# A change to a kernel

A Trainium2 kernel in raw Bass. Each change is traced through the code before it is run; then its result is given, and at the end why.

## The inputs

From the reference program:

~~~python
kernel_name = 'mk_cond_resid_d1_seqx_r2_bb4d94'
~~~

The reference program's inputs, by name, type and shape:

~~~text
x: float32 [64, 128, 512]
fside_16xSxS_0: float32 [16, 128, 128]
cond_64: float32 [64, 64]
mask_BxS_bk0: bool [64, 128]
L0_cond_g_in: float32 [512]
L0_cond_null_attn_bias: float32 [16]
L0_cond_Wq: float32 [512, 1024]
L0_cond_Wkv: float32 [512, 128]
L0_cond_Wo: float32 [1024, 512]
L0_cond_g_out: float32 [512]
~~~

## The kernel

This version passes the check below. Parts that the changes do not touch are left out, as marked.

~~~python
from contextlib import ExitStack
import concourse.bass as bass
from concourse import mybir
F32 = mybir.dt.float32
F32R = mybir.dt.float32r
U8 = mybir.dt.uint8
ALU = mybir.AluOpType
ACT = mybir.ActivationFunctionType
P = 128
B, N, DIM = 64, 128, 512
H, DH = 16, 64
INNER = H * DH
EPS = 1e-5
SCALE = DH ** -0.5
MASKED = 1e38
KT = DIM // P
WP = 4
KX = 2
XT = KT // KX
BY_PE = 2
OT = INNER // P
GB = 2
TOK = GB * N
GROUPS = B // GB
HC = 4
HALF = N // 2
BLK = 32
BOT, TOP = 2 * N, 2 * HALF
WIDE = N + HALF
CB = H // HC
CG = GB * CB
PAIRS = GROUPS // 2
CP = 2 * CG
QT = INNER // P
WBLOCKS = (BOT + TOP) // BLK
PLAN = {"pv": 6, "heads": 6, "out": 7, "stats": 8, "norm": 8, "add": 10}
LAG_T = 2
FRONT = {
# ... lines 39 to 45 left out
PARTS = [("kv", 0)] + [("q", i) for i in range(QT)]
USE = {part: j for j, part in enumerate(PARTS)}
USES = len(PARTS)
WARM = 30
STEP_HEADS, STEP_KV, STEP_STATS, STEP_TURN, STEP_XH, STEP_V, STEP_XN, STEP_XL, STEP_MASK = 2, 2, 3, 3, 3, 3, 5, 7, 7
ITEMS = (
    [(1, 0), (1, 1), (1, 2), (0, 0)],
    [(1, 0), (1, 1), (1, 2), (1, 3), (0, 0), (0, 1)],
)
def attention_block(nc, x, attn_bias, null_kv, mask, g_in, null_bias, wq, wkv, wo, g_out, out):
# ... lines 56 to 58 left out
    with ExitStack() as ctx:
        def sb(name, shape, dt=F32):
            return ctx.enter_context(nc.sbuf_tensor(name, shape, dt))
        def psum(name, shape):
            return ctx.enter_context(nc.psum_tensor(name, shape, F32))
        def sem(name):
            return ctx.enter_context(nc.semaphore(name))
        small = sb("small", [P, 64])
        columns = iter(range(64))
        def cols(width, rows=P):
            first = [next(columns) for _ in range(width)][0]
            return small[0:rows, first:first + width]
        ident = sb("ident", [P, P])
        wq_hi, wq_lo = sb("wq_hi", [P, KT, INNER], F32R), sb("wq_lo", [P, KT, INNER], F32R)
        wkv_hi, wkv_lo = sb("wkv_hi", [P, KT, 2 * DH], F32R), sb("wkv_lo", [P, KT, 2 * DH], F32R)
        wo_hi, wo_lo = sb("wo_hi", [P, OT, DIM], F32R), sb("wo_lo", [P, OT, DIM], F32R)
        w_raw = sb("w_raw", [P, WP, KT * INNER // WP])
        bias_c = sb("bias_c", [P, CB, BOT + TOP])
        nb_row = sb("nb_row", [P, CB, 2])
        gin_col = cols(KT)
        gout_row = sb("gout_row", [P, DIM])
        nk_col = cols(1, rows=DH)
# ... lines 81 to 85 left out
        eps_col = cols(2)
# ... lines 87 to 96 left out
        xn = sb("xn", [P, GB, DIM])
        x_split = sb("x_split", [P, GB, N // BLK, P])
        x_turned = sb("x_turned", [P, KT, TOK])
        xt_hi, xt_lo = sb("xt_hi", [P, 2, KT, TOK], F32R), sb("xt_lo", [P, 2, KT, TOK], F32R)
# ... lines 101 to 118 left out
        y_shift = cols(2)
# ... lines 120 to 122 left out
        ps_s = [psum(f"ps_s{e}", [P, 512]) for e in range(2)]
        ps_pv = [psum(f"ps_pv{g}", [P, DIM]) for g in range(4)]
        ps_proj = [psum(f"ps_proj{i}", [P, 512]) for i in range(2)]
        ps_o = ps_pv[0]
        LAST = PAIRS - 1
        N_LAST, B_LAST, F_LAST = CP * LAST + CG, B - GB, GROUPS - 1
        o_of, ps_o_of = {}, {B - 3: ps_proj[0], B - 2: ps_proj[1], B - 1: ps_s[0]}
        ld_cols, ld_rows = sem("ld_cols"), sem("ld_rows")
        ld_wkv = sem("ld_wkv")
        ld_gout = sem("ld_gout")
        ld_wq, ld_wo = [sem(f"ld_wq{i}") for i in range(WP)], [sem(f"ld_wo{i}") for i in range(WP)]
        ld_bias = sem("ld_bias")
# ... lines 135 to 139 left out
        stored = [sem(f"stored{i}") for i in range(2)]
        ident_zero, ident_made = sem("ident_zero"), sem("ident_made")
        causal_zero, causal_made = sem("causal_zero"), sem("causal_made")
        filled = sem("filled")
        waits_taken = sem("waits_taken")
        wkv_hi_made, wkv_lo_made = sem("wkv_hi_made"), sem("wkv_lo_made")
        wq_hi_made, wq_lo_made, wo_hi_made = sem("wq_hi_made"), sem("wq_lo_made"), sem("wo_hi_made")
        wo_lo_by_dve, wo_lo_by_pool = sem("wo_lo_by_dve"), sem("wo_lo_by_pool")
        shifts_made = sem("shifts_made")
        bias_shifted, bias_made = sem("bias_shifted"), sem("bias_made")
# ... lines 150 to 152 left out
        xn_made = sem("xn_made")
        x_turned_made = sem("x_turned_made")
        proj_done = sem("proj_done")
        xt_hi_made, xt_lo_made = sem("xt_hi_made"), sem("xt_lo_made")
        k_made, v_raw_made, v_made = sem("k_made"), sem("v_raw_made"), sem("v_made")
        q_made = sem("q_made")
# ... lines 159 to 165 left out
            sem("y_stat_made"), sem("y_mv_made"), sem("y_var_made"), sem("y_rstd_made"), sem("y_shift_made"))
        y_nrm_made, y_g_made, y_out_made = sem("y_nrm_made"), sem("y_g_made"), sem("y_out_made")
        last_g_made, last_out_made = sem("last_g_made"), sem("last_out_made")
        COL_LOADS, ROW_LOADS, BIAS_LOADS, V_LOADS = 4, 2, 8, 8
        SPLITS = (N // BLK) * (P // BLK)
        wkv_raw = y_nrm[:, 0]
        def wq_piece(w, i):
            return w[:, :, INNER // WP * i:INNER // WP * (i + 1)]
        def wo_piece(w, i):
            return w[:, OT // WP * i:OT // WP * (i + 1)]
        def raw_piece(i, k):
            return w_raw[:, i].rearrange("p (k n) -> p k n", k=k)
        def wait(eng, s, value):
            if isinstance(value, int) and value <= 0:
                return
            eng.wait_ge(s, value)
        def apart(eng):
            eng.sem_inc(waits_taken, 1)
        def run_pairs(eng, body):
            body(0, True, False)
            with eng.Fori(1, PAIRS - 1) as p:
                body(p, False, False)
            body(PAIRS - 1, False, True)
        def run_pairs_ahead(eng, body):
            body(0, True, True, False)
            with eng.Fori(1, PAIRS - 2) as p:
                body(p, False, True, False)
            body(PAIRS - 2, False, False, False)
            body(PAIRS - 1, False, False, True)
        def three_ahead(p, t, loads, last):
            if t // CG and loads:
                yield 2 * p + 4, p + 2, 0
            elif not (t // CG or last):
                yield 2 * p + 3, p + 1, 1
        def bot_top(row):
            return row[:, 0:BOT].rearrange("p (e n) -> p e n", e=2), row[:, BOT:].rearrange("p (e n) -> p e n", e=2)
        def steps(first, last):
            return range(CG if first else 0, CG if last else CP)
        def live(t, lag, first, last):
            return not (first and t < lag) and t - lag < CP
        def due(what, p, t, first, last):
            for back in range(-3, 4):
                if 4 * back + PLAN[what] == t and not (first and back < 0):
                    yield 2 * GB * p + back, back
        def of_tile(ps):
            return ps[:, 0:2 * N].rearrange("p (c l q) -> p c l q", c=CB, l=2)
        def outs_before_heads(batch):
            return batch - 1 if isinstance(batch, int) and batch >= B_LAST else batch
        def place_of(o, g):
            return o[:, g // 2].rearrange("p c (l h q) -> p c l h q", l=2, h=2)[:, :, :, g % 2]
        def as_heads(xt):
            return xt[:, 0].rearrange("p k (c n) -> p (k c) n", c=2).rearrange("p (u c) n -> p u c n", u=2)
        o_of[B - 2] = as_heads(xt_hi), as_heads(xt_lo)
        def heads_of(batch):
            return o_of.get(batch, (o_hi, o_lo)) if isinstance(batch, int) else (o_hi, o_lo)
        def out_bank(batch):
            return ps_o_of.get(batch, ps_o) if isinstance(batch, int) else ps_o
        def bank_of(slot, kind, i):
            return ps_proj[(slot + (i if kind == "x" else USE[kind, i])) % 2]
        def proj_count(f, kind, i):
            before = USES * f + XT * (min(f, BY_PE - 1) + 1 if isinstance(f, int) else BY_PE)
            return before - XT + i + 1 if kind == "x" else before + USE[kind, i] + 1
        def halves_of(f, slot, i, from_pe):
            k = slice(KX * i, KX * (i + 1))
            if from_pe:
                turned = bank_of(slot, "x", i)[:]
            else:
                turned = x_turned[:, k].rearrange("p k n -> p (k n)")
            return turned, *(xt[:, slot, k].rearrange("p k n -> p (k n)") for xt in (xt_hi, xt_lo))
        def front_parts(p, t, first, last):
            if t >= CP:
                return
            for kind, i, ahead in FRONT.get(t % CG, ()):
                if last and t // CG + ahead == 2:
                    continue
                yield 2 * p + t // CG + ahead, (t // CG + ahead) % 2, kind, i
        block = ctx.enter_context(nc.Block())
        @block.sync
        def _(sp):
            def load_x(q, k):
                sp.dma_start(x_in[:, k], x_pairs[q, :, GB * k:GB * (k + 1), :]).then_inc(ld_x[k], 16)
            def load_mask(q, k):
                sp.dma_start(mask_u8[:, k].rearrange("p b n -> p (b n)"),
                             mask_pairs[q, TOK * k:TOK * (k + 1)].partition_broadcast(P)).then_inc(ld_mask[k], 16)
            def load_x_and_mask(q, k):
                sp.wait_ge(xn_made, GB * (2 * q + k - 1))
                apart(sp)
                sp.wait_ge(mask_made, 2 * q + k - 1)
                apart(sp)
                load_x(q, k)
                load_mask(q, k)
            def load_res(q, i):
                sp.dma_start(x_res[:, i % GB], x_pairs[q, :, i, :]).then_inc(ld_res[i % GB], 16)
# ... lines 259 to 288 left out
            load_x(0, 0)
            sp.dma_start(wkv_raw.rearrange("p (k n) -> p k n", k=KT),
                         wkv.rearrange("(k p) n -> p k n", p=P)).then_inc(ld_wkv, 16)
            for i in range(WP):
                sp.dma_start(raw_piece(i, KT), wq_piece(wq.rearrange("(k p) n -> p k n", p=P), i)).then_inc(ld_wq[i], 16)
            by_head = attn_bias.rearrange("(c u e) i j -> u e i c j", u=2, e=2)
            for u in range(2):
                up = slice(HALF * u, HALF * (u + 1))
                for e in range(2):
                    sp.dma_start(bias_c[up, :, N * e:N * (e + 1)], by_head[u, e, HALF:N]).then_inc(ld_bias, 16)
                    sp.dma_start(bias_c[up, :, BOT + HALF * e:BOT + HALF * (e + 1)],
                                 by_head[u, e, 0:HALF, :, 0:HALF]).then_inc(ld_bias, 16)
            load_x(0, 1)
            load_mask(0, 1)
            def load_wo(i):
                sp.wait_ge(wq_lo_made, KT * (i + 1))
                sp.dma_start(raw_piece(i, OT // WP),
                             wo_piece(wo.rearrange("(k p) n -> p k n", p=P), i)).then_inc(ld_wo[i], 16)
# ... lines 307 to 346 left out
        def _(pe):
            def scores(p, t):
                m, slot, b = CP // 2 * p + t // 2, t // CG, t // CB % GB
                wait(pe, s_read, 4 * m)
                if t // CB % GB == 0:
                    wait(pe, q_made, QT * (2 * p + t // CG) + HC // 2 * (t % CB) + 4)
                    if t % CB == 0:
                        wait(pe, k_made, 2 * (2 * p + t // CG) + 2)
                apart(pe)
                for s, late in ((0, 1), (1, 1), (0, 0), (1, 0)):
                    from_ = N * b + HALF * late
                    for e in range(2):
                        rows = slice(DH * e, DH * (e + 1))
                        scored = ps_s[e][:, WIDE * s:WIDE * s + N] if late else ps_s[e][:, WIDE * s + N:WIDE * (s + 1)]
                        for u in range(2):
                            mm = pe.matmul(scored[HALF * u:HALF * (u + 1)],
                                           q_sb[rows, slot, t % CB + s, u, from_:from_ + HALF],
                                           keys[rows, slot, b, 0:N if late else HALF],
                                           start=(s == 0 and late == 1), stop=(s == 1 and late == 0))
                            if s == 1 and not late:
                                mm.then_inc(s_done, 1)
# ... lines 368 to 389 left out
            def project_out_half(batch, u):
# ... lines 391 to 396 left out
                if u == 1:
                    mm.then_inc(o_done, 1)
            def project_out(batch):
                for u in range(2):
                    project_out_half(batch, u)
            def project(ps, slot, w_hi, w_lo, cols):
                todo = [(k, w, xt) for k in range(KT) for w, xt in ((w_hi, xt_hi), (w_lo, xt_hi), (w_hi, xt_lo))]
                for j, (k, w, xt) in enumerate(todo):
                    mm = pe.matmul(ps[:, 0:TOK], w[:, k, cols], xt[:, slot, k], start=(j == 0), stop=(j == len(todo) - 1))
                return mm
            def front(f, slot, kind, i):
                ps = bank_of(slot, kind, i)
                by_pe = isinstance(f, int) and f < BY_PE
                if kind == "x":
                    wait(pe, q_made, QT * f - XT + i + 1)
                    if i == 0:
                        wait(pe, xn_made, GB * (f + 1))
                    for j in range(KX * GB):
                        k, b = KX * i + j // GB, j % GB
                        mm = pe.transpose(ps[:, N * j:N * (j + 1)], xn[:, b, P * k:P * (k + 1)], ident[:])
                elif kind == "kv":
                    if isinstance(f, int) and f == 0:
                        pe.wait_ge(wkv_lo_made, KT)
                    if not by_pe:
                        wait(pe, q_made, QT * f - 1)
                    wait(pe, xt_lo_made, XT * (f + 1))
                    mm = project(ps, slot, wkv_hi, wkv_lo, slice(0, 2 * DH))
                else:
                    if i == 0 and not by_pe:
                        wait(pe, q_made, QT * f)
                    elif i == 1:
                        wait(pe, v_raw_made, f + 1)
                    elif i > 1:
                        wait(pe, q_made, QT * f + i - 1)
                    if isinstance(f, int) and f == 0:
                        wait(pe, wq_lo_made, KT * (i * WP // QT + 1))
                    mm = project(ps, slot, wq_hi, wq_lo, slice(P * i, P * (i + 1)))
                mm.then_inc(proj_done, 1)
            def first_group():
                pe.wait_ge(ident_made, 1)
                for _ in range(WARM):
                    pe.transpose(ps_s[0][:, 0:P], ident[:], ident[:])
                for i in range(XT):
                    front(0, 0, "x", i)
                front(0, 0, "kv", 0)
                for i in range(4):
                    front(0, 0, "q", i)
                scores(0, 0)
                for i in range(4, QT):
                    front(0, 0, "q", i)
                scores(0, 2)
                for i in range(XT):
                    front(1, 1, "x", i)
                front(1, 1, "kv", 0)
                front(1, 1, "q", 0)
                scores(0, 4)
                front(1, 1, "q", 1)
                front(1, 1, "q", 2)
                scores(0, 6)
                front(1, 1, "q", 3)
                front(1, 1, "q", 4)
                values(0, 0, 0)
                front(1, 1, "q", 5)
                pe.wait_ge(wo_lo_by_dve, WP // 2)
                pe.wait_ge(wo_lo_by_pool, WP // 2)
                project_out(0)
# ... lines 463 to 495 left out
        def _(dve):
            def logits(n, t):
                s = t % 2
                wait(dve, bias_b_made, n + 1)
                wait(dve, s_done, 2 * (n - s) + 4)
                wait(dve, exp_made, n - 1)
                apart(dve)
                for i, (bias, out_) in enumerate(zip(bot_top(bias_b[:, s]), (logit_bot[:, s], logit_top[:, s]))):
                    keys_ = bias.shape[2]
                    for e in range(2):
                        from_ = WIDE * s + N * i
                        ins = nc.vector.tensor_tensor_reduce(
                            out_[:, e, 0:keys_], ps_s[e][:, from_:from_ + keys_], bias[:, e], -1.0, 0.0,
                            ALU.add, ALU.min, neg_max[:, s, 2 * i + e:2 * i + e + 1])
                    ins.then_inc(s_read, 1)
            def inverse(n, t):
                s = t % 2
                wait(dve, exp_made, n + 1)
                wait(dve, nrm_made, n - 1)
                nc.vector.reciprocal(w_inv[:, s], w_sum[:, s]).then_inc(inv_made, 1)
            def transposed(n, batch, t):
                s, c, par = t % 2, t % CB, t // CB % 2
                wait(dve, nrm_made, n + 1)
                if c == 0:
                    wait(dve, pv_done, 8 * (batch - 1))
                nc.vector.transpose(wt[:, par, :, c], w_nrm[:, s]).then_inc(wt_made, 1)
# ... lines 522 to 528 left out
            def out_stats(batch, back):
                b = back % GB
                wait(dve, o_done, batch + 1)
                wait(dve, y_mv_made, batch)
                nc.vector.bn_stats(y_stats[:, b], out_bank(batch)[:]).then_inc(y_stat_made, 1)
            def out_mean_var(batch, back):
                b = back % GB
                wait(dve, y_stat_made, batch + 1)
                apart(dve)
                nc.vector.bn_aggr(y_mv[:, b], y_stats[:, b]).then_inc(y_mv_made, 1)
            def x_stats_of(q, k):
                f = 2 * q + k
                wait(dve, ld_x[k], 16 * q + 16)
                for b in range(GB):
                    wait(dve, x_mv_made, GB * f + b - 1)
                    nc.vector.bn_stats(x_stats[:, b], x_in[:, k, b]).then_inc(x_stat_made, 1)
            def x_mean_var_of(f):
                wait(dve, x_shift_made, f)
                for b in range(GB):
                    wait(dve, x_stat_made, GB * f + b + 1)
                    apart(dve)
                    nc.vector.bn_aggr(x_mv[:, b], x_stats[:, b]).then_inc(x_mv_made, 1)
            def turned(f):
                wait(dve, ld_split, 16 * SPLITS * (f - BY_PE + 1))
                wait(dve, xt_lo_made, XT * f)
                nc.vector.transpose(x_turned[:].rearrange("p k (a j) -> p a k j", j=BLK),
                                    x_split[:].rearrange("p b a (k i) -> p (b a) k i", i=BLK)).then_inc(x_turned_made, 1)
            def x_low(f, slot, i, from_pe):
                x_raw, hi, lo = halves_of(f, slot, i, from_pe)
                wait(dve, xt_hi_made, XT * f + i + 1)
                nc.vector.tensor_tensor(lo, x_raw, hi.bitcast(F32), ALU.subtract).then_inc(xt_lo_made, 1)
            def mask_of(f, k):
                wait(dve, ld_mask[k], 8 * (f - k) + 16)
                wait(dve, bias_b_made, CG * (f - 1))
                nc.vector.tensor_scalar(mask_add[:, k], mask_u8[:, k], MASKED, -MASKED, ALU.mult,
                                        ALU.add).then_inc(mask_made, 1)
            def spread_v_of(f, slot):
                wait(dve, ld_v, 16 * V_LOADS * (f + 1))
                wait(dve, pv_done, 8 * (2 * f - 2))
                nc.vector.transpose(v32[:, slot].rearrange("p b j (a d) -> p a (b j) d", a=2),
                                    v_rep[:].rearrange("p a (j k) -> p a j k", k=BLK)).then_inc(v_made, 1)
            def front(f, slot, kind, i):
                if kind == "x":
                    x_low(f, slot, i, True)
                elif kind == "q":
                    wait(dve, proj_done, proj_count(f, kind, i))
                    nc.vector.tensor_copy(q_sb[:, slot, i // 2, i % 2], bank_of(slot, kind, i)[:, 0:TOK]).then_inc(q_made, 1)
            nc.vector.memset(eps_col[:], EPS)
            nc.vector.memset(pow_col[:], -0.5)
            nc.vector.memset(minus_one[:], -1.0)
            nc.vector.memset(logit_bot[:, :, :, N:N + 1], 0.0)
            nc.vector.memset(logit_top[:, :, :, HALF:HALF + 1], 0.0).then_inc(filled, 1)
            x_stats_of(0, 0)
            x_mean_var_of(0)
            dve.wait_ge(ld_cols, 16 * COL_LOADS)
            dve.wait_ge(wkv_hi_made, KT)
            for k in range(KT):
                nc.vector.scalar_tensor_tensor(
                    out=wkv_lo[:, k], in0=wkv_raw[:, 2 * DH * k:2 * DH * (k + 1)], scalar=gin_col[:, k:k + 1],
                    in1=wkv_hi[:, k].bitcast(F32), op0=ALU.mult, op1=ALU.subtract).then_inc(wkv_lo_made, 1)
            nc.vector.tensor_scalar(k_shift[:], nk_col[:], -SCALE, None, ALU.mult).then_inc(shifts_made, 1)
            nc.vector.tensor_scalar(v_shift[:], nv_col[:], -1.0, None, ALU.mult).then_inc(shifts_made, 1)
            mask_of(0, 0)
            def wq_low(i):
                dve.wait_ge(wq_hi_made, KT * (i + 1))
                for k in range(KT):
                    nc.vector.scalar_tensor_tensor(
                        out=wq_piece(wq_lo, i)[:, k], in0=raw_piece(i, KT)[:, k], scalar=gin_col[:, k:k + 1],
                        in1=wq_piece(wq_hi, i)[:, k].bitcast(F32), op0=ALU.mult,
                        op1=ALU.subtract).then_inc(wq_lo_made, 1)
            def wo_low(i):
                dve.wait_ge(wo_hi_made, i + 1)
                nc.vector.tensor_tensor(wo_piece(wo_lo, i), raw_piece(i, OT // WP), wo_piece(wo_hi, i).bitcast(F32),
                                        ALU.subtract).then_inc(wo_lo_by_dve, 1)
            def first_group():
                def q_copies(f, *tiles):
                    for i in tiles:
                        front(f, f, "q", i)
                def turn(t):
                    for s in range(2):
                        transposed(t + s, t // CB, t + s)
                def x_low_of(f, from_pe):
                    for i in range(XT):
                        x_low(f, f % 2, i, from_pe)
                x_low_of(0, True)
                wq_low(0)
                q_copies(0, 0)
                wq_low(1)
                q_copies(0, 1)
                wq_low(2)
                q_copies(0, 2, 3)
                wq_low(3)
                logits(0, 0)
                x_stats_of(0, 1)
                x_mean_var_of(1)
                logits(1, 1)
                inverse(0, 0)
                x_stats_of(1, 0)
                x_mean_var_of(2)
                inverse(1, 1)
                logits(2, 2)
                x_low_of(1, True)
                logits(3, 3)
                turn(0)
                inverse(2, 2)
                mask_of(1, 1)
                wo_low(2)
                inverse(3, 3)
                q_copies(1, 0)
                logits(4, 4)
                logits(5, 5)
                turn(2)
                q_copies(1, 1)
                inverse(4, 4)
                wo_low(3)
                inverse(5, 5)
                q_copies(1, 2)
                spread_v_of(0, 0)
                logits(6, 6)
                logits(7, 7)
                turn(4)
                q_copies(1, 3)
                inverse(6, 6)
                q_copies(1, 4)
                inverse(7, 7)
                turned(BY_PE)
                for g in range(4):
                    heads_lo(0, g)
                q_copies(1, 5)
                mask_of(2, 0)
                x_low_of(BY_PE, False)
                x_stats_of(1, 1)
                x_mean_var_of(3)
# ... lines 662 to 716 left out
                def turn(t):
                    for s in range(2):
                        transposed(N_LAST + t + s, B_LAST + (t + s) // CB, CG + t + s)
                def heads(batch):
                    for g in range(4):
                        heads_lo(batch, g)
# ... lines 723 to 773 left out
        def _(act):
# ... lines 775 to 787 left out
            def heads_hi(batch, g):
                hi, _ = heads_of(batch)
                wait(act, pv_done, 8 * batch + 8)
                wait(act, o_done, outs_before_heads(batch))
                nc.scalar.activation(place_of(hi, g), of_tile(ps_pv[g]), ACT.Identity,
                                     bias=nv_col[:, 0:1]).then_inc(o_hi_made, 1)
            def out_norm(batch, back):
                b = back % GB
                wait(act, y_shift_made, batch + 1)
                nc.scalar.activation(y_nrm[:, b], out_bank(batch)[:], ACT.Identity, bias=y_shift[:, b:b + 1],
                                     scale=y_rstd[:, b:b + 1]).then_inc(y_nrm_made, 1)
            def x_norm(f, slot):
                wait(act, x_shift_made, f + 1)
                if isinstance(f, int) and 0 < f <= BY_PE:
                    wait(act, proj_done, proj_count(f - 1, "x", XT - 1))
                if not (isinstance(f, int) and f <= BY_PE):
                    wait(act, ld_split, 16 * SPLITS * (f - BY_PE))
                for b in range(GB):
                    normed = xn[:, b].rearrange("p (r k i) -> p k r i", r=P // BLK, k=KT)
                    if isinstance(f, int) and f < BY_PE:
                        normed = xn[:, b].rearrange("p (k r i) -> p k r i", r=P // BLK, k=KT)
                    nc.scalar.activation(normed, x_in[:, slot, b].rearrange("p (k r i) -> p k r i", r=P // BLK, k=KT),
                                         ACT.Identity, bias=x_shift[:, b:b + 1],
                                         scale=x_rstd[:, b:b + 1]).then_inc(xn_made, 1)
            def x_high(f, slot, i, from_pe):
                x_raw, hi, lo = halves_of(f, slot, i, from_pe)
                if from_pe:
                    wait(act, proj_done, proj_count(f, "x", i))
                else:
                    wait(act, x_turned_made, f - BY_PE + 1)
                    wait(act, proj_done, proj_count(f - 2, "q", QT - 1))
                nc.scalar.copy(hi, x_raw).then_inc(xt_hi_made, 1)
            def front(f, slot, kind, i):
                if kind == "x":
                    x_high(f, slot, i, True)
                elif kind == "kv":
                    ps = bank_of(slot, kind, i)
                    wait(act, proj_done, proj_count(f, kind, i))
                    for half in range(2):
                        nc.scalar.activation(keys[DH * half:DH * (half + 1), slot].rearrange("p b n -> p (b n)"),
                                             ps[0:DH, 0:TOK], ACT.Identity,
                                             bias=k_shift[:, 0:1], scale=SCALE).then_inc(k_made, 1)
                    wait(act, ld_v, 16 * V_LOADS * f)
                    nc.scalar.activation(v_raw[DH:P], ps[DH:P, 0:TOK], ACT.Identity,
                                         bias=v_shift[DH:P, 0:1]).then_inc(v_raw_made, 1)
            act.dma_start(gin_col[:], g_in.rearrange("(k p) -> p k", p=P),
                          allow_slow_non_contiguous=True).then_inc(ld_cols, 16)
            act.dma_start(nk_col[:], null_kv[0].rearrange("(d o) -> d o", o=1)).then_inc(ld_cols, 16)
            for half in range(2):
                act.dma_start(nv_col[DH * half:DH * (half + 1)],
                              null_kv[1].rearrange("(d o) -> d o", o=1)).then_inc(ld_cols, 16)
            act.dma_start(mask_u8[:, 0].rearrange("p b n -> p (b n)"),
                          mask_pairs[0, 0:TOK].partition_broadcast(P)).then_inc(ld_mask[0], 16)
            null_by_head = null_bias.rearrange("(c u e) -> u c e", u=2, e=2)
            for u in range(2):
                act.dma_start(nb_row[HALF * u:HALF * (u + 1)], null_by_head[u].partition_broadcast(HALF),
                              allow_slow_non_contiguous=True).then_inc(ld_rows, 16)
            act.wait_ge(ld_cols, 16 * COL_LOADS)
            act.wait_ge(ld_wkv, 16)
            for k in range(KT):
                nc.scalar.activation(wkv_hi[:, k], wkv_raw[:, 2 * DH * k:2 * DH * (k + 1)], ACT.Copy,
                                     scale=gin_col[:, k:k + 1]).then_inc(wkv_hi_made, 1)
            x_norm(0, 0)
            act.wait_ge(filled, 1)
            def wq_high(i):
                act.wait_ge(ld_wq[i], 16)
                for k in range(KT):
                    nc.scalar.activation(wq_piece(wq_hi, i)[:, k], raw_piece(i, KT)[:, k], ACT.Copy,
                                         scale=gin_col[:, k:k + 1]).then_inc(wq_hi_made, 1)
            def wo_high(i):
                act.wait_ge(ld_wo[i], 16)
                nc.scalar.copy(wo_piece(wo_hi, i), raw_piece(i, OT // WP)).then_inc(wo_hi_made, 1)
            def first_group():
                def q_copies(*tiles):
                    for i in tiles:
                        wait(act, proj_done, proj_count(0, "q", i))
                        nc.scalar.copy(q_sb[:, 0, i // 2, i % 2], bank_of(0, "q", i)[:, 0:TOK]).then_inc(q_made, 1)
                def soft(t):
                    exponentials(t, t, 1)
                    exponentials(t, t, 0)
                def x_high_of(f, from_pe):
                    for i in range(XT):
                        x_high(f, f % 2, i, from_pe)
                x_high_of(0, True)
                wq_high(0)
                act.wait_ge(shifts_made, 2)
                front(0, 0, "kv", 0)
                for i in range(1, WP):
                    wq_high(i)
                wo_high(0)
                q_copies(4)
                soft(0)
                q_copies(5, 6)
                x_norm(1, 1)
                q_copies(7)
                soft(1)
                wo_high(1)
                x_high_of(1, True)
                x_norm(BY_PE, 0)
                soft(2)
                front(1, 1, "kv", 0)
                soft(3)
                wo_high(2)
                soft(4)
                wo_high(3)
                soft(5)
                soft(6)
                soft(7)
                for g in range(4):
                    heads_hi(0, g)
                x_high_of(BY_PE, False)
                x_norm(3, 1)
# ... lines 900 to 926 left out
                def soft(t):
                    exponentials(N_LAST + t, CG + t, 1)
                    exponentials(N_LAST + t, CG + t, 0)
                def heads(batch):
                    for g in range(4):
                        heads_hi(batch, g)
# ... lines 933 to 945 left out
        def _(pool):
            def masked_bias(n, g, t):
                slot, b, c, s = t // CG % 2, t // CB % GB, t % CB, t % 2
                if t % CG == 0:
                    wait(pool, mask_made, g + 1)
                wait(pool, s_read, 2 * (n - 1))
                for out_, bias in zip(bot_top(bias_b[:, s]), bot_top(bias_c[:, c])):
                    keys_ = out_.shape[2]
                    key_mask = mask_add[:, slot, b, 0:keys_].unsqueeze(1).to_broadcast([P, 2, keys_])
                    ins = nc.gpsimd.tensor_tensor(out_, bias, key_mask, ALU.add)
                ins.then_inc(bias_b_made, 1)
            def normalize(n, t):
                s = t % 2
                wait(pool, inv_made, n + 1)
                wait(pool, wt_made, n - 1)
                for i, (out_, w_exp) in enumerate(zip(bot_top(w_nrm[:, s]), (exp_bot, exp_top))):
                    keys_ = out_.shape[2]
                    ins = nc.gpsimd.tensor_tensor(out_, w_exp[:, s, :, 0:keys_],
                                                  w_inv[:, s, 2 * i:2 * i + 2].unsqueeze(2).to_broadcast([P, 2, keys_]),
                                                  ALU.mult)
                ins.then_inc(nrm_made, 1)
            def x_rstd_of(f):
                wait(pool, x_mv_made, GB * (f + 1))
                wait(pool, x_rstd_made, f)
                nc.gpsimd.tensor_tensor(x_var[:], x_mv[:, :, 1], eps_col[:], ALU.add).then_inc(x_var_made, 1)
                wait(pool, x_var_made, f + 1)
                wait(pool, xn_made, GB * f)
                nc.gpsimd.tensor_tensor(x_rstd[:], x_var[:], pow_col[:], ALU.pow).then_inc(x_rstd_made, 1)
                wait(pool, x_rstd_made, f + 1)
                wait(pool, x_shift_made, f)
                nc.gpsimd.tensor_tensor(x_mr[:], x_mv[:, :, 0], x_rstd[:], ALU.mult).then_inc(x_mr_made, 1)
                wait(pool, x_mr_made, f + 1)
                nc.gpsimd.tensor_tensor(x_shift[:], x_mr[:], minus_one[:], ALU.mult).then_inc(x_shift_made, 1)
# ... lines 979 to 1003 left out
            def stored_before(batch, b):
                return 8 * (batch - b)
# ... lines 1006 to 1018 left out
            def make_bias(i):
                cs = slice(2 * i, 2 * i + 2)
                for k, part in enumerate((bias_c[:, cs, 0:BOT], bias_c[:, cs, BOT:])):
                    part = part.rearrange("p c (e n) -> p c e n", e=2)
                    shift = nb_row[:, cs].unsqueeze(3).to_broadcast(list(part.shape))
                    nc.gpsimd.tensor_tensor(part, part, shift, ALU.subtract).then_inc(bias_shifted, 1)
                pool.wait_ge(bias_shifted, 2 * i + 2)
                for keys_, part in ((N, bias_c[:, cs, 0:BOT]), (HALF, bias_c[:, cs, BOT:])):
                    own = part.rearrange("p c (e n) -> p c e n", e=2)[:, :, :, keys_ - HALF:keys_]
                    mask_ = causal[:].unsqueeze(1).unsqueeze(1).to_broadcast(list(own.shape))
                    nc.gpsimd.tensor_tensor(own, own, mask_, ALU.add).then_inc(bias_made, 1)
                pool.wait_ge(bias_made, 2 * i + 2)
            def wo_low(i):
                pool.wait_ge(wo_hi_made, i + 1)
                nc.gpsimd.tensor_tensor(wo_piece(wo_lo, i), raw_piece(i, OT // WP), wo_piece(wo_hi, i).bitcast(F32),
                                        ALU.subtract).then_inc(wo_lo_by_pool, 1)
            def first_group():
                def bias(n):
                    masked_bias(n, n // CG, n)
                pool.wait_ge(ld_rows, 16 * ROW_LOADS)
                pool.wait_ge(ld_bias, 16 * BIAS_LOADS)
                make_bias(0)
                bias(0)
                bias(1)
                make_bias(1)
                x_rstd_of(1)
                bias(2)
                normalize(0, 0)
                x_rstd_of(BY_PE)
                bias(3)
                normalize(1, 1)
                bias(4)
                wo_low(0)
                normalize(2, 2)
                bias(5)
                normalize(3, 3)
                bias(6)
                normalize(4, 4)
                bias(7)
                wo_low(1)
                normalize(5, 5)
                bias(8)
                normalize(6, 6)
                bias(9)
                normalize(7, 7)
                x_rstd_of(3)
# ... lines 1065 to 1086 left out
                def bias(t):
                    masked_bias(N_LAST + t, F_LAST, CG + t)
                def normal(t):
                    normalize(N_LAST + t, CG + t)
# ... lines 1091 to 1110 left out
_INS = ["x", "fside_16xSxS_0", "cond_64", "mask_BxS_bk0", "L0_cond_g_in", "L0_cond_null_attn_bias", "L0_cond_Wq",
        "L0_cond_Wkv", "L0_cond_Wo", "L0_cond_g_out"]
def kernel(**inputs):
# ... lines 1114 to 1119 left out
    for name in _INS:
        a = _np.ascontiguousarray(inputs[name])
        arrays[f"in_{name}_dram"] = a
        args.append(nc.dram_tensor(f"in_{name}_dram", a.shape, _mybir.dt.from_np(a.dtype), kind="ExternalInput").ap())
    out = nc.dram_tensor("out_dram", (B, N, DIM), F32, kind="ExternalOutput").ap()
# ... lines 1125 to 1128 left out
~~~

## The check

Each version is built for the chip and then run in the instruction-level simulator with its race detector on. The run must end, and the outputs must be finite and agree with the reference within bounds. A version can fail by a data race, a semaphore race, a deadlock, NaN or inf, wrong values, a read of memory that it has not written, or a refusal by the build. The simulator fills memory that was never written with NaN and refuses most reads of bytes that still belong to an earlier tile. The race detector takes semaphore waits and drains, with what follows from them, as order. Queue order serves between TensorE's matmuls and transposes, except in the row-tile case below; on another engine it does not order a compute instruction's write after an earlier compute instruction's read, whatever the distance. It also counts as data races, when nothing orders them, two engines on one PSUM bank and 32-partition quadrant, reads included; two matmuls from different row tiles of one tiling mode into one bank and quadrant; and two Pool instructions in which different Q7 cores both read or both write the same 16 partitions, the cores being counted from each operand's start partition. A wait on an engine's compute instruction covers its earlier compute instructions. Most reads of SBUF or PSUM bytes last written under another tensor's name are refused, padding included.

## Change 1, to the kernel above

~~~diff
--- before.py
+++ after.py
@@ -46,7 +46,8 @@
 PARTS = [("kv", 0)] + [("q", i) for i in range(QT)]
 USE = {part: j for j, part in enumerate(PARTS)}
 USES = len(PARTS)
-WARM = 30
+WARM = 50
+WARM_X = 10
 STEP_HEADS, STEP_KV, STEP_STATS, STEP_TURN, STEP_XH, STEP_V, STEP_XN, STEP_XL, STEP_MASK = 2, 2, 3, 3, 3, 3, 5, 7, 7
 ITEMS = (
     [(1, 0), (1, 1), (1, 2), (0, 0)],
@@ -74,6 +75,7 @@
         wo_hi, wo_lo = sb("wo_hi", [P, OT, DIM], F32R), sb("wo_lo", [P, OT, DIM], F32R)
         w_raw = sb("w_raw", [P, WP, KT * INNER // WP])
         bias_c = sb("bias_c", [P, CB, BOT + TOP])
+        nb_all = sb("nb_all", [P, H])
         nb_row = sb("nb_row", [P, CB, 2])
         gin_col = cols(KT)
         gout_row = sb("gout_row", [P, DIM])
@@ -127,7 +129,8 @@
         LAST = PAIRS - 1
         N_LAST, B_LAST, F_LAST = CP * LAST + CG, B - GB, GROUPS - 1
         o_of, ps_o_of = {}, {B - 3: ps_proj[0], B - 2: ps_proj[1], B - 1: ps_s[0]}
-        ld_cols, ld_rows = sem("ld_cols"), sem("ld_rows")
+        ld_gin, ld_cols, ld_rows = sem("ld_gin"), sem("ld_cols"), sem("ld_rows")
+        x_by_pe, nb_made = sem("x_by_pe"), sem("nb_made")
         ld_wkv = sem("ld_wkv")
         ld_gout = sem("ld_gout")
         ld_wq, ld_wo = [sem(f"ld_wq{i}") for i in range(WP)], [sem(f"ld_wo{i}") for i in range(WP)]
@@ -140,9 +143,10 @@
         stored = [sem(f"stored{i}") for i in range(2)]
         ident_zero, ident_made = sem("ident_zero"), sem("ident_made")
         causal_zero, causal_made = sem("causal_zero"), sem("causal_made")
-        filled = sem("filled")
+        filled, table_loaded = sem("filled"), sem("table_loaded")
         waits_taken = sem("waits_taken")
         wkv_hi_made, wkv_lo_made = sem("wkv_hi_made"), sem("wkv_lo_made")
+        wq_hi_by_pool = sem("wq_hi_by_pool")
         wq_hi_made, wq_lo_made, wo_hi_made = sem("wq_hi_made"), sem("wq_lo_made"), sem("wo_hi_made")
         wo_lo_by_dve, wo_lo_by_pool = sem("wo_lo_by_dve"), sem("wo_lo_by_pool")
         shifts_made = sem("shifts_made")
@@ -166,7 +170,7 @@
             sem("y_stat_made"), sem("y_mv_made"), sem("y_var_made"), sem("y_rstd_made"), sem("y_shift_made"))
         y_nrm_made, y_g_made, y_out_made = sem("y_nrm_made"), sem("y_g_made"), sem("y_out_made")
         last_g_made, last_out_made = sem("last_g_made"), sem("last_out_made")
-        COL_LOADS, ROW_LOADS, BIAS_LOADS, V_LOADS = 4, 2, 8, 8
+        COL_LOADS, BIAS_LOADS, V_LOADS = 3, 8, 8
         SPLITS = (N // BLK) * (P // BLK)
         wkv_raw = y_nrm[:, 0]
         def wq_piece(w, i):
@@ -221,14 +225,15 @@
         def out_bank(batch):
             return ps_o_of.get(batch, ps_o) if isinstance(batch, int) else ps_o
         def bank_of(slot, kind, i):
-            return ps_proj[(slot + (i if kind == "x" else USE[kind, i])) % 2]
+            return ps_proj[(slot + USE[kind, i]) % 2]
         def proj_count(f, kind, i):
-            before = USES * f + XT * (min(f, BY_PE - 1) + 1 if isinstance(f, int) else BY_PE)
-            return before - XT + i + 1 if kind == "x" else before + USE[kind, i] + 1
+            return USES * f + USE[kind, i] + 1
+        def x_bank(i):
+            return ps_pv[1 + i]
         def halves_of(f, slot, i, from_pe):
             k = slice(KX * i, KX * (i + 1))
             if from_pe:
-                turned = bank_of(slot, "x", i)[:]
+                turned = x_bank(i)[:]
             else:
                 turned = x_turned[:, k].rearrange("p k n -> p (k n)")
             return turned, *(xt[:, slot, k].rearrange("p k n -> p (k n)") for xt in (xt_hi, xt_lo))
@@ -239,6 +244,14 @@
                 if last and t // CG + ahead == 2:
                     continue
                 yield 2 * p + t // CG + ahead, (t // CG + ahead) % 2, kind, i
+        by_head = attn_bias.rearrange("(c u e) i j -> u e i c j", u=2, e=2)
+        def load_bias_late(eng, u, e):
+            eng.dma_start(bias_c[HALF * u:HALF * (u + 1), :, N * e:N * (e + 1)],
+                          by_head[u, e, HALF:N]).then_inc(ld_bias, 16)
+        def load_bias_early(eng, u, e):
+            up = slice(HALF * u, HALF * (u + 1))
+            eng.dma_start(bias_c[up, :, BOT + HALF * e:BOT + HALF * (e + 1)],
+                          by_head[u, e, 0:HALF, :, 0:HALF]).then_inc(ld_bias, 16)
         block = ctx.enter_context(nc.Block())
         @block.sync
         def _(sp):
@@ -289,16 +302,16 @@
             load_x(0, 0)
             sp.dma_start(wkv_raw.rearrange("p (k n) -> p k n", k=KT),
                          wkv.rearrange("(k p) n -> p k n", p=P)).then_inc(ld_wkv, 16)
-            for i in range(WP):
+            def load_wq(i):
                 sp.dma_start(raw_piece(i, KT), wq_piece(wq.rearrange("(k p) n -> p k n", p=P), i)).then_inc(ld_wq[i], 16)
-            by_head = attn_bias.rearrange("(c u e) i j -> u e i c j", u=2, e=2)
+            load_wq(0)
+            load_wq(1)
             for u in range(2):
-                up = slice(HALF * u, HALF * (u + 1))
                 for e in range(2):
-                    sp.dma_start(bias_c[up, :, N * e:N * (e + 1)], by_head[u, e, HALF:N]).then_inc(ld_bias, 16)
-                    sp.dma_start(bias_c[up, :, BOT + HALF * e:BOT + HALF * (e + 1)],
-                                 by_head[u, e, 0:HALF, :, 0:HALF]).then_inc(ld_bias, 16)
+                    load_bias_early(sp, u, e)
+            load_wq(2)
             load_x(0, 1)
+            load_wq(3)
             load_mask(0, 1)
             def load_wo(i):
                 sp.wait_ge(wq_lo_made, KT * (i + 1))
@@ -406,19 +419,9 @@
                 return mm
             def front(f, slot, kind, i):
                 ps = bank_of(slot, kind, i)
-                by_pe = isinstance(f, int) and f < BY_PE
-                if kind == "x":
-                    wait(pe, q_made, QT * f - XT + i + 1)
-                    if i == 0:
-                        wait(pe, xn_made, GB * (f + 1))
-                    for j in range(KX * GB):
-                        k, b = KX * i + j // GB, j % GB
-                        mm = pe.transpose(ps[:, N * j:N * (j + 1)], xn[:, b, P * k:P * (k + 1)], ident[:])
-                elif kind == "kv":
-                    if isinstance(f, int) and f == 0:
-                        pe.wait_ge(wkv_lo_made, KT)
-                    if not by_pe:
-                        wait(pe, q_made, QT * f - 1)
+                by_pe = isinstance(f, int) and f == 0
+                if kind == "kv":
+                    wait(pe, q_made, QT * f - 1)
                     wait(pe, xt_lo_made, XT * (f + 1))
                     mm = project(ps, slot, wkv_hi, wkv_lo, slice(0, 2 * DH))
                 else:
@@ -432,21 +435,43 @@
                         wait(pe, wq_lo_made, KT * (i * WP // QT + 1))
                     mm = project(ps, slot, wq_hi, wq_lo, slice(P * i, P * (i + 1)))
                 mm.then_inc(proj_done, 1)
+            def turn_x(f):
+                for b in range(GB):
+                    wait(pe, xn_made, GB * f + b + 1)
+                    for k in range(KT):
+                        j = GB * (k % KX) + b
+                        bank = x_bank(k // KX)[:, N * j:N * (j + 1)]
+                        mm = pe.transpose(bank, xn[:, b, P * k:P * (k + 1)], ident[:])
+                        if b == GB - 1 and k % KX == KX - 1:
+                            mm.then_inc(x_by_pe, 1)
+            def key_values_of_first():
+                ps = bank_of(0, "kv", 0)
+                pe.wait_ge(wkv_lo_made, KT)
+                pe.wait_ge(xt_hi_made, XT)
+                for w in (wkv_hi, wkv_lo):
+                    for k in range(KT):
+                        pe.matmul(ps[:, 0:TOK], w[:, k], xt_hi[:, 0, k], start=(w is wkv_hi and k == 0), stop=False)
+                pe.wait_ge(xt_lo_made, XT)
+                for k in range(KT):
+                    mm = pe.matmul(ps[:, 0:TOK], wkv_hi[:, k], xt_lo[:, 0, k], start=False, stop=(k == KT - 1))
+                mm.then_inc(proj_done, 1)
             def first_group():
                 pe.wait_ge(ident_made, 1)
                 for _ in range(WARM):
                     pe.transpose(ps_s[0][:, 0:P], ident[:], ident[:])
-                for i in range(XT):
-                    front(0, 0, "x", i)
-                front(0, 0, "kv", 0)
+                turn_x(0)
+                for _ in range(WARM_X):
+                    pe.transpose(ps_s[0][:, 0:P], ident[:], ident[:])
+                key_values_of_first()
                 for i in range(4):
                     front(0, 0, "q", i)
                 scores(0, 0)
-                for i in range(4, QT):
-                    front(0, 0, "q", i)
+                front(0, 0, "q", 4)
+                front(0, 0, "q", 5)
+                turn_x(1)
+                front(0, 0, "q", 6)
+                front(0, 0, "q", 7)
                 scores(0, 2)
-                for i in range(XT):
-                    front(1, 1, "x", i)
                 front(1, 1, "kv", 0)
                 front(1, 1, "q", 0)
                 scores(0, 4)
@@ -580,17 +605,24 @@
             nc.vector.memset(logit_top[:, :, :, HALF:HALF + 1], 0.0).then_inc(filled, 1)
             x_stats_of(0, 0)
             x_mean_var_of(0)
-            dve.wait_ge(ld_cols, 16 * COL_LOADS)
             dve.wait_ge(wkv_hi_made, KT)
             for k in range(KT):
                 nc.vector.scalar_tensor_tensor(
                     out=wkv_lo[:, k], in0=wkv_raw[:, 2 * DH * k:2 * DH * (k + 1)], scalar=gin_col[:, k:k + 1],
                     in1=wkv_hi[:, k].bitcast(F32), op0=ALU.mult, op1=ALU.subtract).then_inc(wkv_lo_made, 1)
+            dve.wait_ge(ld_cols, 16 * COL_LOADS)
             nc.vector.tensor_scalar(k_shift[:], nk_col[:], -SCALE, None, ALU.mult).then_inc(shifts_made, 1)
             nc.vector.tensor_scalar(v_shift[:], nv_col[:], -1.0, None, ALU.mult).then_inc(shifts_made, 1)
             mask_of(0, 0)
+            dve.wait_ge(ld_rows, 16)
+            for u in range(2):
+                up = slice(HALF * u, HALF * (u + 1))
+                nc.vector.tensor_copy(nb_row[up], nb_all[up].rearrange("p (c u e) -> p u c e", u=2, e=2)[:, u]).then_inc(nb_made, 1)
             def wq_low(i):
-                dve.wait_ge(wq_hi_made, KT * (i + 1))
+                if i == 1:
+                    dve.wait_ge(wq_hi_by_pool, KT)
+                else:
+                    dve.wait_ge(wq_hi_made, KT * (1 if i == 0 else i))
                 for k in range(KT):
                     nc.vector.scalar_tensor_tensor(
                         out=wq_piece(wq_lo, i)[:, k], in0=raw_piece(i, KT)[:, k], scalar=gin_col[:, k:k + 1],
@@ -612,22 +644,22 @@
                         x_low(f, f % 2, i, from_pe)
                 x_low_of(0, True)
                 wq_low(0)
+                wq_low(1)
                 q_copies(0, 0)
-                wq_low(1)
+                x_stats_of(0, 1)
+                x_mean_var_of(1)
                 q_copies(0, 1)
                 wq_low(2)
                 q_copies(0, 2, 3)
+                logits(0, 0)
+                logits(1, 1)
                 wq_low(3)
-                logits(0, 0)
-                x_stats_of(0, 1)
-                x_mean_var_of(1)
-                logits(1, 1)
                 inverse(0, 0)
+                x_low_of(1, True)
                 x_stats_of(1, 0)
                 x_mean_var_of(2)
                 inverse(1, 1)
                 logits(2, 2)
-                x_low_of(1, True)
                 logits(3, 3)
                 turn(0)
                 inverse(2, 2)
@@ -799,7 +831,7 @@
             def x_norm(f, slot):
                 wait(act, x_shift_made, f + 1)
                 if isinstance(f, int) and 0 < f <= BY_PE:
-                    wait(act, proj_done, proj_count(f - 1, "x", XT - 1))
+                    wait(act, x_by_pe, XT * f)
                 if not (isinstance(f, int) and f <= BY_PE):
                     wait(act, ld_split, 16 * SPLITS * (f - BY_PE))
                 for b in range(GB):
@@ -812,7 +844,7 @@
             def x_high(f, slot, i, from_pe):
                 x_raw, hi, lo = halves_of(f, slot, i, from_pe)
                 if from_pe:
-                    wait(act, proj_done, proj_count(f, "x", i))
+                    wait(act, x_by_pe, XT * f + i + 1)
                 else:
                     wait(act, x_turned_made, f - BY_PE + 1)
                     wait(act, proj_done, proj_count(f - 2, "q", QT - 1))
@@ -831,24 +863,25 @@
                     nc.scalar.activation(v_raw[DH:P], ps[DH:P, 0:TOK], ACT.Identity,
                                          bias=v_shift[DH:P, 0:1]).then_inc(v_raw_made, 1)
             act.dma_start(gin_col[:], g_in.rearrange("(k p) -> p k", p=P),
-                          allow_slow_non_contiguous=True).then_inc(ld_cols, 16)
+                          allow_slow_non_contiguous=True).then_inc(ld_gin, 16)
+            act.wait_ge(filled, 1)
+            nc.scalar.copy(y_shift[:], eps_col[:]).then_inc(table_loaded, 1)
+            for u in range(2):
+                for e in range(2):
+                    load_bias_late(act, u, e)
+            act.dma_start(nb_all[:], null_bias.partition_broadcast(P)).then_inc(ld_rows, 16)
             act.dma_start(nk_col[:], null_kv[0].rearrange("(d o) -> d o", o=1)).then_inc(ld_cols, 16)
             for half in range(2):
                 act.dma_start(nv_col[DH * half:DH * (half + 1)],
                               null_kv[1].rearrange("(d o) -> d o", o=1)).then_inc(ld_cols, 16)
             act.dma_start(mask_u8[:, 0].rearrange("p b n -> p (b n)"),
                           mask_pairs[0, 0:TOK].partition_broadcast(P)).then_inc(ld_mask[0], 16)
-            null_by_head = null_bias.rearrange("(c u e) -> u c e", u=2, e=2)
-            for u in range(2):
-                act.dma_start(nb_row[HALF * u:HALF * (u + 1)], null_by_head[u].partition_broadcast(HALF),
-                              allow_slow_non_contiguous=True).then_inc(ld_rows, 16)
-            act.wait_ge(ld_cols, 16 * COL_LOADS)
+            act.wait_ge(ld_gin, 16)
             act.wait_ge(ld_wkv, 16)
             for k in range(KT):
                 nc.scalar.activation(wkv_hi[:, k], wkv_raw[:, 2 * DH * k:2 * DH * (k + 1)], ACT.Copy,
                                      scale=gin_col[:, k:k + 1]).then_inc(wkv_hi_made, 1)
             x_norm(0, 0)
-            act.wait_ge(filled, 1)
             def wq_high(i):
                 act.wait_ge(ld_wq[i], 16)
                 for k in range(KT):
@@ -872,26 +905,26 @@
                 wq_high(0)
                 act.wait_ge(shifts_made, 2)
                 front(0, 0, "kv", 0)
-                for i in range(1, WP):
-                    wq_high(i)
+                wq_high(2)
+                wq_high(3)
+                x_norm(1, 1)
+                soft(0)
+                q_copies(4)
+                soft(1)
+                q_copies(5)
+                x_high_of(1, True)
+                q_copies(6, 7)
                 wo_high(0)
-                q_copies(4)
-                soft(0)
-                q_copies(5, 6)
-                x_norm(1, 1)
-                q_copies(7)
-                soft(1)
-                wo_high(1)
-                x_high_of(1, True)
-                x_norm(BY_PE, 0)
                 soft(2)
                 front(1, 1, "kv", 0)
                 soft(3)
+                wo_high(1)
+                soft(4)
                 wo_high(2)
-                soft(4)
+                soft(5)
+                x_norm(BY_PE, 0)
+                soft(6)
                 wo_high(3)
-                soft(5)
-                soft(6)
                 soft(7)
                 for g in range(4):
                     heads_hi(0, g)
@@ -1035,13 +1068,18 @@
             def first_group():
                 def bias(n):
                     masked_bias(n, n // CG, n)
-                pool.wait_ge(ld_rows, 16 * ROW_LOADS)
+                pool.wait_ge(ld_gin, 16)
+                pool.wait_ge(ld_wq[1], 16)
+                for k in range(KT):
+                    nc.gpsimd.tensor_scalar(wq_piece(wq_hi, 1)[:, k], raw_piece(1, KT)[:, k], gin_col[:, k:k + 1], None,
+                                            ALU.mult).then_inc(wq_hi_by_pool, 1)
+                pool.wait_ge(nb_made, 2)
                 pool.wait_ge(ld_bias, 16 * BIAS_LOADS)
                 make_bias(0)
                 bias(0)
+                x_rstd_of(1)
                 bias(1)
                 make_bias(1)
-                x_rstd_of(1)
                 bias(2)
                 normalize(0, 0)
                 x_rstd_of(BY_PE)
~~~

### Trace

1. Hunks in order.
 - `WARM` 50, new `WARM_X`: PE transposes of `ident` into `ps_s[0]`.
 - New `nb_all` [128,16]: 64 bytes per partition.
 - New semaphores `ld_gin`, `x_by_pe`, `nb_made`, `table_loaded`, `wq_hi_by_pool`. `COL_LOADS` becomes 3 and `ROW_LOADS` goes.
 - `bank_of` and `proj_count` lose "x"; `x_bank(i)` is `ps_pv[1 + i]`.
 - Bias loads are split between SP and ACT, and the `wq` loads are spread out.
 - PE: `front` loses "x"; `turn_x` and `key_values_of_first` are added; the first group is reordered.
 - DVE: copies into `nb_row`; new waits in `wq_low`; first group reordered.
 - ACT: `x_by_pe` waits, the early `y_shift` copy, DMA order, and first-group order of `wo_high`, `x_norm`, `soft`, `q_copies`.
 - Pool: makes `wq_hi` piece 1, waits `nb_made`, and `x_rstd_of(1)` moves up.

2. Loads and small columns. `ld_cols` gets nk plus two nv loads, 48 = 16*3. `gin_col` has `ld_gin`; ACT waits for it before `wkv_hi`, DVE follows through `wkv_hi_made`, and Pool waits for it itself. `ld_bias` gets four SP and four ACT loads, 128 in all, and its only printed wait is for the full 128, so a partial mixture cannot meet it. The early and late regions together are the old eight.

3. `nb_row`: `nb_all` is broadcast under `ld_rows` 16. For each u the source view is [64,4,2], equal to `nb_row[up]`, and input and output start on the same partition (0 or 64). Pool waits `nb_made` 2 before `make_bias`. The new columns are written before they are read.

4. The early copy `nc.scalar.copy(y_shift[:], eps_col[:])` is [128,2] to [128,2]. `filled` is on a later DVE memset than the `eps_col` one, so its wait covers that write. `table_loaded` is never waited on, which is harmless. The later writer of `y_shift` is in `y_scale`, left out; nothing printed contradicts its order.

5. Does the `wq` piece accounting hold? ACT makes pieces 0, 2, 3, giving `wq_hi_made` 4, 8, 12. DVE waits 4 for i=0, `wq_hi_by_pool` 4 for i=1, 8 for i=2 and 12 for i=3. Each wait matches its piece. `load_wo(1)` waits `wq_lo_made` 8, which through DVE's wait also follows Pool's reads of `raw_piece(1)`. Pool's `tensor_scalar` uses SBUF operands only and a [P,1] scalar.

6. Do the turned x banks collide? `turn_x(0)` increments at b=1,k=1 and at b=1,k=3. The first completes all four blocks of `ps_pv[1]`, the second those of `ps_pv[2]`. `x_high` waits 1 then 2, so PE is then on the other bank. DVE's `x_low` waits `xt_hi_made` 1 then 2, while ACT can only be one bank on. `turn_x(1)` follows `pe.wait_ge(xt_lo_made, XT)`, so the first readers are done. `values` comes after `front(1,1,"kv",0)` with `xt_lo_made` 4, so the second readers are done too. `x_norm(1,1)` waits `x_by_pe` 2 before overwriting `xn`.

7. Projection banks. Group 0 has kv in bank 0, q0 in 1, and so on to q6 in 1 and q7 in 0. Group 1 kv goes to bank 1 after `q_made` 7, and its q0 to bank 0 after 8. `proj_count(0,"q",7)` is 9, agreeing with nine increments per group. In `key_values_of_first`, only the first of 12 matmuls has start, and no other matmul comes between. `scores(0,0)` waits `q_made` 4 before q4 is projected, so ACT's increments cannot stand in for DVE's. This is sound.

8. Now the order across engines. Pool: `bias(0)`, `x_rstd_of(1)` (needs `x_mv_made` 4, which DVE makes after q0), `bias(1)`. ACT's `x_norm(1,1)` needs `x_shift_made` 2, which is reachable. DVE then runs logits 0 and 1, `wq_low(3)` and `inverse(0,0)` after soft(0). `x_low_of(1)` follows ACT's `x_high_of(1)`, which needs PE `turn_x(1)` after q5, also reachable. `logits(2,2)` needs `s_done` 8 from `scores(0,2)`, which needs `q_made` 8 from ACT's `q_copies(6, 7)`, placed before `wo_high(0)`. The run gets through logits 3.

9. Are the `wo_high` calls still early enough? New ACT order: `wo_high(0)`, `soft(2)`, kv, `soft(3)`, `wo_high(1)`, `soft(4)`, `wo_high(2)`, `soft(5)`, `x_norm(BY_PE, 0)`, `soft(6)`, `wo_high(3)`, `soft(7)`. DVE keeps `logits(3, 3)`, `turn(0)`, `inverse(2, 2)`, `mask_of(1, 1)`, `wo_low(2)`, `inverse(3, 3)`, `q_copies(1, 0)`, `logits(4, 4)`. DVE's `wo_low(2)` begins `dve.wait_ge(wo_hi_made, i + 1)`, that is 3. Before `soft(4)` ACT has made only `wo_high(0)` and `wo_high(1)`, so `wo_hi_made` is 2. The third increment stands behind `soft(4)`. In the old order `wo_high(2)` stood between `soft(3)` and `soft(4)`.

10. Can `soft(4)` run without `logits(4, 4)`? The body of `exponentials` is left out, but its input for n=4 is what `logits(4, 4)` writes to `logit_bot`, `logit_top` and `neg_max` of slot 0. Logits 4 is behind `wo_low(2)` on the same DVE stream. A correct `exponentials` must wait for it, as the version that passed would otherwise race. So ACT at `soft(4)` waits for DVE's logits 4, and DVE at `wo_low(2)` waits for ACT's third `wo_high`. No other printed line increments `wo_hi_made`.

11. The same pattern repeats. `wo_low(3)` waits 4 and stands before `logits(6, 6)`, while `wo_high(3)` is now behind `soft(6)`. Pool's `wo_low(0)` needs 1, which `wo_high(0)` before `soft(2)` supplies.

12. Weighing. The banks, load counts and turned x close. The ACT/DVE cycle over `wo_hi_made` 3 and logits 4 occurs on every schedule, so the forecast is that the run stops in the first group. What remains open is only the hidden wait in `exponentials`.

Verdict before the run: it deadlocks (chance of passing: 3 in 100).

### Result

The version deadlocked.

~~~text
DeadlockException: Deadlock detected!
simulate(): machine quiescent with 39 timeline(s) still parked — deadlock:
  core 0 I-101: parked on SemWait { wait: SyncWait { sync_type: semaphore, id: 151, ant_name: Some("xn_made"), wait_mode: sem_ge_imm, wait_value: Some(6), wait_reg: None }, receive_overhead_ns: 0 }
  core 0 I-2838: parked on SemWait { wait: SyncWait { sync_type: semaphore, id: 138, ant_name: Some("wo_hi_made"), wait_mode: sem_ge_imm, wait_value: Some(3), wait_reg: None }, receive_overhead_ns: 7 }
  core 0 I-4542: parked on SemWait { wait: SyncWait { sync_type: semaphore, id: 161, ant_name: Some("s_read"), wait_mode: sem_ge_imm, wait_value: Some(9), wait_reg: None }, receive_overhead_ns: 8 }
  core 0 I-5621: parked on SemWait { wait: SyncWait { sync_type: semaphore, id: 164, ant_name: Some("inv_made"), wait_mode: sem_ge_imm, wait_value: Some(4), wait_reg: None }, receive_overhead_ns: 8 }
[cut]
~~~

## Trying a fix

Steps 9 to 11 found it. `wo_hi_made` 3 is DVE's `wo_low(2)`; `s_read` 9 is likely ACT's hidden wait in `soft(4)`, `inv_made` 4 Pool's `normalize(3, 3)`. `wo_high(2)` must precede `soft(4)` and `wo_high(3)` `soft(6)`. The list is cut.

~~~diff
--- before.py
+++ after.py
@@ -920,10 +920,10 @@
                 soft(3)
                 wo_high(1)
+                wo_high(2)
                 soft(4)
-                wo_high(2)
                 soft(5)
                 x_norm(BY_PE, 0)
+                wo_high(3)
                 soft(6)
-                wo_high(3)
                 soft(7)
                 for g in range(4):
~~~

DVE's `wo_low(2)` now finds three increments before ACT needs logits 4, and `wo_low(3)` finds four before logits 6. Counts and space stay as they were. The `wo` loads' own wait is for `wq_lo_made`, which DVE has completed. The remaining risk is left-out SP order around the `xn_made` 6 wait, since `x_norm(BY_PE, 0)` stays late, or a race beyond the point reached so far. The printed dependencies close, so passing is likely. Chance of passing: 85 in 100.

The patched version passed the check.

The run confirms that the ACT order cures the cycle in the simulator; the patched version was not run on a chip. It gives up the late placing of `wo_high(2)` and `wo_high(3)`: `soft(4)` and `soft(6)` now queue behind them. "must precede" holds only while DVE's order stays; moving `wo_low(2)` and `wo_low(3)` later on DVE is the other place. The two moves were not tested apart. `s_read` 9 was a guess at left-out lines.

## Why change 1 failed

The rule comes from the code: two in-order streams stop for good when each waits for something behind the other's wait. Before the change, `wo_high(2)` stood ahead of `soft(4)` and `wo_high(3)` ahead of `soft(5)`, so neither `wo_low` had to wait for an exponential that needed later logits. A chip would hang too (not run): the Trainium skill's page on debugging hangs lists unsatisfiable semaphore waits as a usual cause.

The trace in hindsight. The forecast was right, by the true cause. Step 9 decided it, and its count holds. The recount agrees on `s_done` 8 for `logits(2, 2)`, `proj_count(0,"q",7)` 9, `ld_bias` 128 and `x_mv_made` 4.

Step 10 rested on the left-out body of `exponentials`. The wait for `s_read` 9, one above the 8 left by logits 3, supports it: the printed waits on `s_read` all take even values, so this one is in a left-out part. Step 4 left open the order of the later writer of `y_shift`, which is not printed; the pass of the patched version supports it for the checker. Step 11's second cycle, over `wo_hi_made` 4, was not reached in the failing run, and the patched version removes it by putting `wo_high(3)` ahead of `soft(6)`.

To carry over. When a producer is moved later in one engine's stream, find its consumer on the other engine and check that nothing now ahead of the producer needs work that stands behind that consumer's wait.
